# A change to a kernel

A Trainium2 kernel in raw Bass. Each change is traced through the code before it is run; then its result is given, and at the end why.

## The inputs

From the reference program:

~~~python
kernel_name = 'mk_decoder_postln_d1_seqx_r8_1fca56'
~~~

The reference program's inputs, by name, type and shape:

~~~text
x: float32 [32, 64, 512]
ctx_4096: float32 [32, 64, 512]
L0_attn_freqs_cos: float32 [1, 64]
L0_attn_freqs_sin: float32 [1, 64]
L0_attn_wq: float32 [4096, 512]
L0_attn_wk: float32 [1024, 512]
L0_attn_wv: float32 [1024, 512]
L0_attn_wo: float32 [512, 4096]
L0_attn_k_cache: float32 [128, 32, 8, 128]
L0_attn_v_cache: float32 [128, 32, 8, 128]
L0_attn_block_idx: int32 [16]
L0_xattn_Wq: float32 [512, 4096]
L0_xattn_bq: float32 [4096]
L0_xattn_Wkv: float32 [512, 2048]
L0_xattn_bkv: float32 [2048]
L0_xattn_Wo: float32 [4096, 512]
L0_xattn_bo: float32 [512]
L0_ffn_W: float32 [512, 512]
L0_ffn_b: float32 [512]
L0_ffn_A: float32 [8, 512, 16]
L0_ffn_B: float32 [8, 16, 512]
L0_ffn_p_scores: float32 [8]
~~~

## The kernel

This version passes the check below. Parts that the changes do not touch are left out, as marked.

~~~python
import concourse.bass as bass
from concourse import mybir
from contextlib import ExitStack
F32 = mybir.dt.float32
F32R = mybir.dt.float32r
I32 = mybir.dt.int32
U32 = mybir.dt.uint32
ALU = mybir.AluOpType
ACT = mybir.ActivationFunctionType
AX = mybir.AxisListType
D = 512
T = 2048
NT = T // 128
NC = D // 128
NH = 32
G = 8
HD = 128
KEYS = 576
HALF = KEYS // 2
SCALE = float(HD) ** -0.5
LN_EPS = 1e-5
E_R = 128
class Count:
    def __init__(self, h):
        self.h, self.n = h, 0
class Queue:
    def __init__(self):
        self.ops, self.seen = [], {}
    def wait(self, *tokens):
        for t in tokens:
            if t is None:
                continue
            if isinstance(t, list):
                self.wait(*t)
                continue
            c, v = t
            if self.seen.get(id(c), 0) < v:
                self.seen[id(c)] = v
                self.ops.append(lambda e, h=c.h, v=v: e.wait_ge(h, v))
    def do(self, fn, count=None, by=1):
        if count is None:
            self.ops.append(fn)
            return None
        self.ops.append(lambda e: fn(e).then_inc(count.h, by))
        count.n += by
        return (count, count.n)
    def run(self, e):
        for op in self.ops:
            op(e)
def decoder_kernel(nc, x, ctx_in, fcos, fsin, wq, wk, wv, wo, k_cache, v_cache, block_idx,
                   xWq, xbq, xWkv, xbkv, xWo, xbo, fW, fb, fA, fB, fp, out):
    with ExitStack() as top:
        pe, dve, act, pool, sp = Queue(), Queue(), Queue(), Queue(), Queue()
        def sem(name):
            return Count(top.enter_context(nc.semaphore(name)))
        def sb(name, shape, dt=F32, scope=top):
            return scope.enter_context(nc.sbuf_tensor(name, shape, dt))
        def pair(name, shape, scope=top):
            return sb(name + "h", shape, F32R, scope), sb(name + "l", shape, F32R, scope)
        def f(ap):
            return ap.bitcast(F32)
# ... lines 62 to 64 left out
        bank = [top.enter_context(nc.psum_tensor(f"bank{i}", [128, 512], F32)) for i in range(2)]
        big = [top.enter_context(nc.psum_tensor(f"big{i}", [128, 2, 512], F32)) for i in range(3)]
        ps_pt = [bank[0], bank[1]]
        ps_s = [big[0], big[1]]
        ps_o = big[2][:, 0, :]
        ps_m = big[2][:, 1, :]
        c_init = sem("c_init")
        c_x = [sem(f"c_x{i}") for i in range(4)]
# ... lines 73 to 87 left out
        c_ctx = [sem(f"c_ctx{i}") for i in range(2)]
        c_q = sem("c_q")
        c_qhi = sem("c_qhi")
        c_qlo = sem("c_qlo")
        c_s = sem("c_s")
        c_max = sem("c_max")
# ... lines 94 to 96 left out
        c_tr = sem("c_tr")
        c_phi = sem("c_phi")
        c_plo = sem("c_plo")
        c_pv = sem("c_pv")
        c_ohi = sem("c_ohi")
        c_olo = sem("c_olo")
        c_wo = sem("c_wo")
        c_add = sem("c_add")
# ... lines 105 to 126 left out
        for q in range(4):
            t_x.append(sp.do(lambda e, q=q: e.dma_start(
                xacc[:, 4 * q:4 * q + 4, :],
                xf[512 * q:512 * q + 512, :].rearrange("(t p) d -> p t d", p=128)), c_x[q], 16))
        def products(dst, terms, count, first=True, final=True):
            tok = None
            for i, (a, b) in enumerate(terms):
                end = i == len(terms) - 1
                tok = pe.do(lambda e, a=a, b=b, s=first and i == 0, z=final and end:
                            e.matmul(dst, a, b, start=s, stop=z), count if end else None)
            return tok
        def split3(ah, al, bh, bl):
            return [(ah, bh), (ah, bl), (al, bh)]
        def transposes(dst, srcs, count):
            tok = None
            for i, s in enumerate(srcs):
                tok = pe.do(lambda e, i=i, s=s: e.transpose(dst[:, 128 * i:128 * i + 128], s, ident[:, :]),
                            count if i == len(srcs) - 1 else None)
            return tok
        def hi_lo(src, hi, lo, t_src, t_free, c_hi, c_lo):
            act.wait(t_src, t_free)
            a = act.do(lambda e: e.activation(hi, src, ACT.Copy), c_hi)
            dve.wait(a)
            return dve.do(lambda e: e.tensor_tensor(lo, src, f(hi), ALU.subtract), c_lo)
        turn = {}
        def transposed_tile(tt, srcs, t_srcs, hT, lT, col, banks):
            k = turn.setdefault("x", 0)
            turn["x"] += 1
            dst = banks[k % len(banks)]
            pe.wait(t_srcs, t_id, turn.get(("x", k % len(banks))))
            t = transposes(dst, srcs, c_xtr)
            v = dst.rearrange("p (c t) -> p c t", c=NC)
            lo = hi_lo(v, hT[:, :, col:col + 128], lT[:, :, col:col + 128], t, None, c_xhi, c_xlo)
            turn[("x", k % len(banks))] = lo
            return t, lo
        def layernorm(tiles, t_in):
# ... lines 163 to 176 left out
            for tt in tiles:
                t = dve.do(lambda e, tt=tt: e.tensor_scalar(
                    xacc[:, tt, :], xacc[:, tt, :], mv[:, tt, 0:1], rstd[:, tt:tt + 1],
                    ALU.subtract, ALU.mult), c_ln)
            return t
        one = ExitStack()
# ... lines 183 to 193 left out
        P = sb("P", [128, 8, KEYS + 64], F32, one)
        pth, ptl = pair("pt", [128, 2, 512], one)
        qTh, qTl = pair("qT", [128, 2, 512], one)
        oh, ol = pair("oT", [128, 3, 512], one)
        cosb = sb("cosb", [128, 64], F32, one)
        sinb = sb("sinb", [128, 64], F32, one)
# ... lines 200 to 251 left out
        def load_raw(dst_view, src):
            s = raw_n[0] % 3
            raw_n[0] += 1
            sp.wait(raw_free[s])
            return s, sp.do(lambda e: e.dma_start(dst_view(raw[:, s, :]), src), c_raw[s], 16)
        def as_rows(r):
            return r
        def as_blocks(r):
            return r.rearrange("p (o d) -> p o d", d=128)
        m_free = [None]
        def weight(loaded, hi, lo, t_free):
            s, t_in = loaded
            pe.wait(t_in, t_id, m_free[0])
            t = transposes(ps_m, [raw[:, s, 128 * c:128 * c + 128] for c in range(4)], c_wtr)
            raw_free[s] = t
            lo_t = hi_lo(ps_m, hi, lo, t, t_free, c_whi, c_wlo)
            m_free[0] = lo_t
            return lo_t
        t_wq, t_wo, t_kT, t_v = {}, {}, {}, {}
        wq_done, wo_done = {}, {}
        k_done, v_done = {}, {}
        t_xT = [None] * 4
        state = {}
        def flat(ap):
            return ap.rearrange("p c d -> p (c d)")
        def gather(g, what, dst, src, count, t_free):
            pool.wait(t_idx, t_free)
            for b in range(4):
                t = pool.do(lambda e, b=b: e.indirect_dma_start(
                    dst[:, b, :], None, src, bass.IndirectOffsetOnAxis(ap=idx[:, g, b:b + 1].bitcast(U32), axis=0)),
                    count, 16)
            state[what] = t
        def task(kind, n):
            if kind == "wq":
                return ("wq", n, lambda: load_raw(as_rows, wq_v[n]))
            if kind == "wo":
                return ("wo", n, lambda: load_raw(as_blocks, wo_v[n]))
            if kind == "wk":
                return ("wk", n, lambda: load_raw(as_rows, wk_v[n]))
            if kind == "wv":
                return ("wv", n, lambda: load_raw(as_rows, wv_v[n]))
            return (kind, n, lambda: None)
        def run_task(kind, n, loaded):
            if kind == "wq":
                t_wq[n] = weight(loaded, flat(wqh[:, n % 4]), flat(wql[:, n % 4]), wq_done.get(n - 4))
            elif kind == "wo":
                t_wo[n] = weight(loaded, woh[:, n % 3], wol[:, n % 3], wo_done.get(n - 3))
            elif kind in ("wk", "wv"):
                state[kind] = weight(loaded, flat(wkvh[:, :, :]), flat(wkvl[:, :, :]), state.get("wkv_done"))
            elif kind == "gk":
                gather(n, "gk", rkv, kc_v, c_gk, state.get("rkv_done"))
            elif kind == "gv":
                gather(n, "gv", rkv, vc_v, c_gv, state.get("rkv_done"))
            elif kind == "rot":
                b = n % 2
                dve.wait(state["gk"], t_rot, state.get("krot_done"))
                src = rkv[:, :, :].rearrange("p b (d o) -> p b d o", o=2)
                dst = krot[:, :, :].rearrange("p b (d o) -> p b d o", o=2)
# ... lines 310 to 317 left out
                dve.do(lambda e: e.tensor_tensor(dst[:, :, :, 0], dst[:, :, :, 0], src[:, :, :, 1], ALU.add), c_kvd)
                t = dve.do(lambda e: e.tensor_tensor(dst[:, :, :, 1], dst[:, :, :, 1], src[:, :, :, 0], ALU.subtract),
                           c_kvd)
                state["rot"] = t
                state["rkv_done"] = t
            elif kind == "kT":
                b = n % 2
                pe.wait(state["rot"], t_id, m_free[0])
                t = transposes(ps_m, [krot[:, j, :] for j in range(4)], c_kv)
                state["krot_done"] = t
                t_kT[n] = m_free[0] = hi_lo(ps_m, kTh[:, b, 0:512], kTl[:, b, 0:512], t, k_done.get(n - 2),
                                            c_kva, c_kvd)
            elif kind == "kn":
                b = n % 2
                pe.wait(state["wk"], m_free[0], t_xT[0])
                terms = []
                for c in range(NC):
                    terms += split3(wkvh[:, c, :], wkvl[:, c, :], xTh[:, c, 0:64], xTl[:, c, 0:64])
                t = products(ps_m[:, 0:64], terms, c_kv)
                state["wkv_done"] = t
                act.wait(t, t_rot, k_done.get(n - 2))
                hi, lo = kTh[:, b, 512:576], kTl[:, b, 512:576]
                a = act.do(lambda e: e.activation(hi, ps_m[:, 0:64], ACT.Identity, scale=cs2[:, 0:1]), c_kva)
                dve.wait(a)
                m_free[0] = dve.do(lambda e: e.scalar_tensor_tensor(
                    lo, ps_m[:, 0:64], cs2[:, 0:1], f(hi), ALU.mult, ALU.subtract), c_kvd)
                state["kn"] = m_free[0]
            elif kind == "vn":
                b = n % 2
                pe.wait(state["wv"], m_free[0], t_xT[0])
                terms = []
                for c in range(NC):
                    terms += split3(xTh[:, c, 0:64], xTl[:, c, 0:64], wkvh[:, c, :], wkvl[:, c, :])
                t = products(ps_m[0:64, 0:128], terms, c_kv)
                state["wkv_done"] = t
                act.wait(t, v_done.get(n - 2), t_v4)
                act.do(lambda e: e.activation(v4a[0:64, b, :], ps_m[0:64, 0:128], ACT.Copy))
                a = act.do(lambda e: e.activation(v4b[0:64, b, :], ps_m[0:64, 0:128], ACT.Copy), c_kva)
                dve.wait(a, state.get("vn"))
                m_free[0] = d = dve.do(lambda e: e.tensor_tensor(
                    vtmp[:, :], ps_m[0:64, 0:128], f(v4b[0:64, b, :]), ALU.subtract), c_kvd)
                sp.wait(d, v_done.get(n - 2))
                state["vn"] = sp.do(lambda e: e.dma_start(f(v4a[64:128, b, :]), f(vtmp[:, :])), c_vn, 16)
            elif kind == "vs":
                b = n % 2
                act.wait(state["gv"], v_done.get(n - 2))
                a = act.do(lambda e: e.activation(vh[:, b], rkv[:, :, :], ACT.Copy), c_kva)
                pool.wait(a)
                t = pool.do(lambda e: e.tensor_tensor(vl[:, b], rkv[:, :, :], f(vh[:, b]), ALU.subtract), c_kvp)
                state["rkv_done"] = t
                t_v[n] = [t]
        run_task("gk", 0, None)
        banks = [bank[0][:, :], bank[1][:, :], ps_o, big[0][:, 0, :], big[0][:, 1, :], big[1][:, 0, :]]
        pre = [task(*a) for a in (("wk", 0), ("wq", 0), ("wq", 1))]
        loads = [p[2]() for p in pre]
        for q in range(4):
            for tt in range(4 * q, 4 * q + 4):
                _, t_xT[q] = transposed_tile(tt, [xacc[:, tt, 128 * c:128 * c + 128] for c in range(NC)],
                                             t_x[q], xTh, xTl, 128 * tt, banks)
        t_pro = t_xT[3]
        run_task("wk", 0, loads[0])
        run_task("rot", 0, None)
        run_task("kn", 0, None)
        run_task("kT", 0, None)
        run_task("wq", 0, loads[1])
        run_task("wq", 1, loads[2])
        run_task("gv", 0, None)
        run_task("wv", 0, task("wv", 0)[2]())
        run_task("vn", 0, None)
        run_task("vs", 0, None)
        plan = {}
        for g in range(G):
            s = 16 * g
            plan[s] = [("wo", 4 * g)]
            plan[s + 1] = [("wo", 4 * g + 1)]
            plan[s + 2] = [("wq", 4 * g + 2)]
            plan[s + 3] = [("wq", 4 * g + 3)]
            plan[s + 8] = [("wo", 4 * g + 2)]
            plan[s + 9] = [("wo", 4 * g + 3)]
            if g + 1 < G:
                plan[s + 4] = [("gk", g + 1), ("wk", g + 1)]
                plan[s + 5] = [("rot", g + 1), ("kn", g + 1), ("gv", g + 1)]
                plan[s + 6] = [("kT", g + 1)]
                plan[s + 7] = [("vs", g + 1)]
                plan[s + 10] = [("wv", g + 1)]
                plan[s + 11] = [("vn", g + 1)]
                plan[s + 12] = [("wq", 4 * g + 4)]
                plan[s + 13] = [("wq", 4 * g + 5)]
        order = [(s, a) for s in sorted(plan) for a in plan[s]]
        queue = [(s, task(*a)) for s, a in order]
        pending = {}
        nxt = [0]
        def prefetch(upto):
            while nxt[0] < len(queue) and queue[nxt[0]][0] <= upto:
                s, (kind, n, load) = queue[nxt[0]]
                pending[(kind, n)] = load()
                nxt[0] += 1
        UNITS = 128
        t_q, t_s, t_max, t_exp, t_rec, t_p = {}, {}, {}, {}, {}, {}
        t_tr, t_plo, t_pv, t_olo, t_wod = {}, {}, {}, {}, {}
        t_addx = [t_pro] * NT
        def head(u):
            return 2 * (u // 8) + u % 2
        def qg(u):
            return (u % 8) // 2
        def q_pe(u):
            h, c0 = head(u), 512 * qg(u)
            pe.wait(t_wq[h], t_xT[qg(u)], m_free[0])
            terms = []
            for c in range(NC):
                terms += split3(wqh[:, h % 4, c, :], wql[:, h % 4, c, :],
                                xTh[:, c, c0:c0 + 512], xTl[:, c, c0:c0 + 512])
            t = products(ps_m, terms, c_q)
            wq_done[h] = t
            t_q[u] = hi_lo(ps_m, qTh[:, u % 2], qTl[:, u % 2], t, t_s.get(4 * (u - 2) + 3), c_qhi, c_qlo)
            m_free[0] = t_q[u]
        def s_pe(u, t):
            i, b = 4 * u + t, (head(u) // 4) % 2
            pe.wait(t_q[u], t_kT[head(u) // 4], state.get("kn"), t_exp.get(i - 2))
            a, z = 128 * t, 128 * t + 128
            dst = ps_s[i % 2]
            terms = split3(qTh[:, u % 2, a:z], qTl[:, u % 2, a:z], kTh[:, b], kTl[:, b])
            for n, (l, r) in enumerate(terms):
                for k in range(2):
                    last = n == 2 and k == 1
                    tok = pe.do(lambda e, l=l, r=r, k=k, n=n: e.matmul(
                        dst[:, k, 0:HALF], l, r[:, HALF * k:HALF * k + HALF], start=n == 0, stop=n == 2),
                        c_s if last else None)
            t_s[i] = tok
            k_done[head(u) // 4] = tok
        def s_max(u, t):
            i = 4 * u + t
            dve.wait(t_s[i])
            t_max[i] = dve.do(lambda e: e.tensor_reduce(
                nmx[:, i % 8:i % 8 + 1], ps_s[i % 2][:, :, 0:HALF], AX.XY, ALU.max, negate=True), c_max)
        def s_exp(u, t):
            i = 4 * u + t
            act.wait(t_max[i], t_tr.get(5 * (u - 2) + 4))
            t_exp[i] = act.do(lambda e: e.activation(
                P[:, i % 8, 0:KEYS].rearrange("p (k n) -> p k n", k=2), ps_s[i % 2][:, :, 0:HALF], ACT.Exp,
                bias=nmx[:, i % 8:i % 8 + 1], scale=1.0, accum_out=rsum[:, i % 8:i % 8 + 1]), c_exp)
        def s_norm(u, t):
            i = 4 * u + t
            dve.wait(t_exp[i])
            t_rec[i] = dve.do(lambda e: e.reciprocal(rrec[:, i % 8:i % 8 + 1], rsum[:, i % 8:i % 8 + 1]), c_rec)
            pool.wait(t_rec[i])
            d = pool.do(lambda e: e.tensor_scalar(
                P[:, i % 8, KEYS:KEYS + 64], P[:, i % 8, 512:KEYS], rrec[:, i % 8:i % 8 + 1], 1.0,
                ALU.mult, ALU.mult), c_p)
            pool.wait(d)
            t_p[i] = pool.do(lambda e: e.tensor_scalar(
                P[:, i % 8, 0:KEYS], P[:, i % 8, 0:KEYS], rrec[:, i % 8:i % 8 + 1], 1.0, ALU.mult, ALU.mult), c_p)
        def tr_pe(u, j):
            k = 5 * u + j
            pe.wait(t_p[4 * u + 3], t_plo.get(k - 2))
            srcs = []
            for t in range(4):
                r = P[:, (4 * u + t) % 8, :]
                srcs.append(r[:, 128 * j:128 * j + 128])
            t_tr[k] = transposes(ps_pt[k % 2], srcs, c_tr)
        def tr_out(u, j):
            k = 5 * u + j
            t_plo[k] = hi_lo(ps_pt[k % 2][:, :], pth[:, k % 2], ptl[:, k % 2], t_tr[k], t_pv.get(k - 2),
                             c_phi, c_plo)
        def pv_pe(u, j):
            k, g = 5 * u + j, head(u) // 4
            b = g % 2
            pe.wait(t_plo[k], t_v[g], state.get("vn"))
            if j == 0:
                pe.wait(t_olo.get(u - 1))
            h, l = pth[:, k % 2], ptl[:, k % 2]
            if j < 4:
                terms = [(vh[:, b, j], h), (vl[:, b, j], h), (vh[:, b, j], l)]
            else:
                terms = [(v4a[:, b], h), (v4b[:, b], l)]
            t_pv[k] = products(ps_o, terms, c_pv, first=j == 0, final=j == 4)
            v_done[g] = t_pv[k]
            if j == 4:
                t_olo[u] = hi_lo(ps_o, oh[:, u % 3], ol[:, u % 3], t_pv[k], t_wod.get(u - 3), c_ohi, c_olo)
        def wo_pe(u, t):
            a, z, tt = 128 * t, 128 * t + 128, 4 * qg(u) + t
            pe.wait(t_olo[u], t_wo[head(u - 1)], t_wo[head(u)], m_free[0])
            terms = []
            for w in (u - 1, u):
                h = head(w)
                terms += split3(oh[:, w % 3, a:z], ol[:, w % 3, a:z], woh[:, h % 3], wol[:, h % 3])
            tok = products(ps_m, terms, c_wo)
            for w in (u - 1, u):
                t_wod[w] = tok
                wo_done[head(w)] = tok
            dve.wait(tok, t_addx[tt])
            m_free[0] = t_addx[tt] = dve.do(lambda e: e.tensor_tensor(
                xacc[:, tt, :], ps_m, xacc[:, tt, :], ALU.add), c_add)
        def score(u, t):
            if 0 <= u < UNITS:
                s_pe(u, t)
                s_max(u, t)
                s_exp(u, t)
        def norm(u, t):
            if 0 <= u < UNITS:
                s_norm(u, t)
        def turned(u, j):
            if 0 <= u < UNITS:
                tr_pe(u, j)
                tr_out(u, j)
        def value(u, j):
            if 0 <= u < UNITS:
                pv_pe(u, j)
        def project(u):
            if 0 <= u < UNITS:
                q_pe(u)
        def wo_steps(u, half):
            w = u - 1 if half == 0 else u - 2
            if w >= 1 and w % 2 == 1 and w < UNITS:
                return [(w, 2 * half), (w, 2 * half + 1)]
            return []
        def wo_run(lst, i):
            if i < len(lst):
                wo_pe(*lst[i])
        prefetch(1)
        project(0)
        for u in range(-1, UNITS + 2):
            todo = wo_steps(u, 0) + wo_steps(u, 1)
            prefetch(u + 2)
            score(u + 1, 0)
            turned(u, 0)
            norm(u + 1, 0)
            turned(u, 1)
            score(u + 1, 1)
            value(u, 0)
            wo_run(todo, 0)
            turned(u, 2)
            norm(u + 1, 1)
            score(u + 1, 2)
            value(u, 1)
            turned(u, 3)
            norm(u + 1, 2)
            score(u + 1, 3)
            value(u, 2)
            wo_run(todo, 1)
            turned(u, 4)
            norm(u + 1, 3)
            value(u, 3)
            project(u + 2)
            value(u, 4)
            for kind, n in plan.get(u, []):
                run_task(kind, n, pending.pop((kind, n)))
        def barrier():
            toks = [(c, c.n) for c in counts if c.n]
            for e in (pe, dve, act, pool, sp):
                e.wait(toks)
        counts = ([c_init, c_cst, c_xtr, c_xhi, c_xlo, c_gk, c_gv, c_wtr, c_whi, c_wlo, c_kv, c_kvd, c_kva, c_kvp, c_vn,
                   c_q, c_qhi, c_qlo, c_s, c_max, c_exp, c_rec, c_p, c_tr, c_phi, c_plo, c_pv, c_ohi, c_olo,
                   c_wo, c_add, c_ln, c_lna, c_bo, c_sub, c_sum, c_ff, c_ffa, c_ffd] + c_raw + c_x + c_ctx)
        barrier()
        one.close()
        two = ExitStack()
        HT = NT // 2
        x2h, x2l = pair("x2T", [128, NC, 1024], two)
        cth, ctl = pair("ctT", [128, NC, 1024], two)
        wh, wl = pair("xw", [128, 6, 512], two)
        uh, ul = pair("xwo", [128, 4, 512], two)
        raw2 = sb("raw2", [128, 4, 512], F32, two)
        rawc = sb("rawc", [128, 2, 512], F32, two)
        kh, kl = pair("xk", [128, 1024], two)
        v2h, v2l = pair("xv", [128, HT, 128], two)
        q2h, q2l = pair("xq", [128, 2, 8, 128], two)
        P2 = sb("P2", [128, 2, 512], F32, two)
        p2h, p2l = pair("xp", [128, 512], two)
        o2h, o2l = pair("xo", [128, 2, 2, 512], two)
        bob = sb("bob", [128, 512], F32, two)
        mx2 = sb("mx2", [128, 2, 8], F32, two)
        sm2 = sb("sm2", [128, 2, 8], F32, two)
        ps_q = [big[0][:, 0, :], big[0][:, 1, :]]
        ps_sc = bank[0]
        ps_tp = bank[1]
        ps_ov = [big[1][:, 0, :], big[1][:, 1, :]]
        ps_w = [big[2][:, 0, :], big[2][:, 1, :]]
        sp.do(lambda e: e.dma_start(bob[:, :], xbo.rearrange("(a d) -> a d", a=1).to_broadcast([128, 512])),
              c_cst, 16)
        sp.do(lambda e: e.dma_start(raw2[0:32, 3, 0:128], xbq.rearrange("(h d) -> h d", d=128)), c_cst, 16)
        t_b = sp.do(lambda e: e.dma_start(raw2[32:48, 3, 0:128], xbkv.rearrange("(h d) -> h d", d=128)), c_cst, 16)
        pe.wait(t_b)
        t = pe.do(lambda e: e.transpose(ps_sc[:, 0:48], raw2[0:48, 3, 0:128], ident[0:48, 0:48]), c_xtr)
        dve.wait(t)
        t_bqk = dve.do(lambda e: e.tensor_copy(bqk[:, :], ps_sc[:, 0:48]), c_kvd)
        raw2_free = [None, None, None, t]
        raw2_n = [0]
        def load2(src, blocks):
            s = raw2_n[0] % 4
            raw2_n[0] += 1
            sp.wait(raw2_free[s])
            dst = raw2[:, s, :].rearrange("p (o d) -> p o d", d=128) if blocks else raw2[:, s, :]
            return s, sp.do(lambda e: e.dma_start(dst, src), c_raw[s], 16)
        wq2_v = xWq.rearrange("(c p) (h d) -> h p c d", p=128, d=128)
        wkv2_v = xWkv.rearrange("(c p) (h d) -> h p c d", p=128, d=128)
        wo2_v = xWo.rearrange("(h p) n -> h p n", p=128)
        t_w, w_done = {}, {}
        def weight2(key, loaded, hi, lo, slot):
            s, t_in = loaded
            act.wait(t_in, w_done.get(slot))
            a = act.do(lambda e: e.activation(hi, raw2[:, s, :], ACT.Copy), c_whi)
            pool.wait(a)
            t_w[key] = raw2_free[s] = pool.do(lambda e: e.tensor_tensor(
                lo, raw2[:, s, :], f(hi), ALU.subtract), c_wlo)
        def w_slot(kind, n):
            if kind == "wk":
                return ("w", 0)
            if kind == "wv":
                return ("w", 1)
            if kind == "wq":
                return ("w", 2 + n % 4)
            return ("u", n % 4)
        def w_load(kind, n):
            if kind == "wk":
                return load2(wkv2_v[n], True)
            if kind == "wv":
                return load2(wkv2_v[G + n], True)
            if kind == "wq":
                return load2(wq2_v[n], True)
            return load2(wo2_v[n], False)
        def w_make(th, kind, n, loaded):
            which, s = w_slot(kind, n)
            hi, lo = (wh[:, s], wl[:, s]) if which == "w" else (uh[:, s], ul[:, s])
            weight2((th, kind, n), loaded, hi, lo, (which, s))
        def w_at(kind, n, c):
            _, s = w_slot(kind, n)
            return wh[:, s, 128 * c:128 * c + 128], wl[:, s, 128 * c:128 * c + 128]
        need = []
        for th in range(2):
            for g in range(G):
                need += [(th, "wk", g), (th, "wq", 4 * g), (th, "wq", 4 * g + 1), (th, "wv", g),
                         (th, "wo", 4 * g), (th, "wo", 4 * g + 1), (th, "wq", 4 * g + 2), (th, "wq", 4 * g + 3),
                         (th, "wo", 4 * g + 2), (th, "wo", 4 * g + 3)]
        fetched = []
        at = [0, 0]
        def w_fetch(n):
            while at[0] < min(n, len(need)):
                fetched.append(w_load(*need[at[0]][1:]))
                at[0] += 1
        def w_next(n):
            for _ in range(n):
                if at[1] < len(need):
                    w_fetch(at[1] + 3)
                    th, kind, k = need[at[1]]
                    w_make(th, kind, k, fetched[at[1]])
                    at[1] += 1
# ... lines 665 to 675 left out
        def ctx_tile(tt, cols):
            s = tt % 2
            sp.wait(rawc_free[s])
            t_in = sp.do(lambda e: e.dma_start(rawc[:, s, :], cf[128 * tt:128 * tt + 128, :]), c_ctx[s], 16)
            t, lo = transposed_tile(tt, [rawc[:, s, 128 * c:128 * c + 128] for c in range(NC)], t_in,
                                    cth, ctl, cols, xbanks)
            rawc_free[s] = t
            t_ct[tt] = lo
        def x2_tile(tt, cols, t_in):
            t, lo = transposed_tile(tt, [xacc[:, tt, 128 * c:128 * c + 128] for c in range(NC)], t_in,
                                    x2h, x2l, cols, xbanks)
            t_x2[tt] = lo
            pool.wait(t, t_b)
            t_addx[tt] = pool.do(lambda e: e.tensor_tensor(xacc[:, tt, :], xacc[:, tt, :], bob[:, :], ALU.add), c_bo)
        xbanks = [ps_tp[:, :], ps_w[0], ps_w[1], ps_ov[0], ps_ov[1]]
        for k in list(turn):
# ... lines 692 to 695 left out
        def rows2(th, s):
            return list(range(HT * th + 4 * s, HT * th + 4 * s + 4))
        def qproj(n):
            th, g, p, s = units[n]
            pe.wait([t_x2[t] for t in rows2(th, s)], t_bqk)
            for j in range(2):
                h = 4 * g + 2 * p + j
                b = q_turn[0] % 2
                q_turn[0] += 1
                pe.wait(t_w[(th, "wq", h)], q_free[b])
                terms = []
                for c in range(NC):
                    terms += split3(*w_at("wq", h, c), x2h[:, c, 512 * s:512 * s + 512],
                                    x2l[:, c, 512 * s:512 * s + 512])
                t = products(ps_q[b], terms, c_q)
                w_done[w_slot("wq", h)] = t
                hi, lo = q2h[:, n % 2, :, 64 * j:64 * j + 64], q2l[:, n % 2, :, 64 * j:64 * j + 64]
                src = ps_q[b].rearrange("p (b i) -> p b i", i=64)
                act.wait(t, qslot_free[n % 2])
                a = act.do(lambda e, hi=hi, src=src, h=h: e.activation(
                    hi, src, ACT.Identity, bias=bqk[:, h:h + 1]), c_qhi)
                dve.wait(a)
                q_free[b] = t2_q[n] = dve.do(lambda e, hi=hi, lo=lo, src=src, h=h: e.scalar_tensor_tensor(
                    lo, src, bqk[:, h:h + 1], f(hi), ALU.add, ALU.subtract), c_qlo)
        def kproj(th, g):
            for s in range(2):
                b = q_turn[0] % 2
                q_turn[0] += 1
                pe.wait(t_w[(th, "wk", g)], [t_ct[t] for t in rows2(th, s)], q_free[b], t_bqk)
                terms = []
                for c in range(NC):
                    terms += split3(*w_at("wk", g, c), cth[:, c, 512 * s:512 * s + 512],
                                    ctl[:, c, 512 * s:512 * s + 512])
                t = products(ps_q[b], terms, c_kv)
                w_done[w_slot("wk", g)] = t
                hi, lo = kh[:, 512 * s:512 * s + 512], kl[:, 512 * s:512 * s + 512]
# ... lines 732 to 735 left out
                q_free[b] = dve.do(lambda e, hi=hi, lo=lo, b=b: e.scalar_tensor_tensor(
                    lo, ps_q[b], bqk[:, 32 + g:33 + g], f(hi), ALU.add, ALU.subtract), c_kvd)
            t2_k[(th, g)] = q_free[b]
        def vproj(th, g):
            for s in range(2):
                b = q_turn[0] % 2
                q_turn[0] += 1
                pe.wait(t_w[(th, "wv", g)], [t_ct[t] for t in rows2(th, s)], q_free[b])
                for i in range(4):
                    a0 = 512 * s + 128 * i
                    terms = []
                    for c in range(NC):
                        terms += split3(cth[:, c, a0:a0 + 128], ctl[:, c, a0:a0 + 128], *w_at("wv", g, c))
                    t = products(ps_q[b][:, 128 * i:128 * i + 128], terms, c_kv)
                w_done[w_slot("wv", g)] = t
                q_free[b] = hi_lo(ps_q[b], flat(v2h[:, 4 * s:4 * s + 4, :]), flat(v2l[:, 4 * s:4 * s + 4, :]),
                                  t, v_free[0], c_kva, c_kvd)
            t2_v[(th, g)] = q_free[b]
        def scores2(n):
            th, g, p, s = units[n]
            pe.wait(t2_q[n], t2_k[(th, g)], sc_free[0])
            for b in range(8):
                qa = [v[:, n % 2, b, :] for v in (q2h, q2l)]
                a0 = 512 * s + 64 * b
                t = products(ps_sc[:, 64 * b:64 * b + 64],
                             split3(qa[0], qa[1], kh[:, a0:a0 + 64], kl[:, a0:a0 + 64]), c_s)
            qslot_free[n % 2] = t
# ... lines 763 to 769 left out
            sc_free[0] = d = dve.do(lambda e: e.tensor_tensor(
                pv, sv, mx2[:, i, :].unsqueeze(2).to_broadcast([128, 8, 64]), ALU.subtract), c_sub)
            act.wait(d)
            x_ = act.do(lambda e: e.activation(P2[:, i, :], P2[:, i, :], ACT.Exp, scale=SCALE), c_exp)
            return x_
        def softmax2(n, x_):
            i = n % 2
            pv = P2[:, i, :].rearrange("p (b k) -> p b k", k=64)
            dve.wait(x_)
            a = dve.do(lambda e: e.tensor_reduce(sm2[:, i, :], pv, AX.X, ALU.add), c_sum)
            dve.wait(a)
            a = dve.do(lambda e: e.reciprocal(sm2[:, i, :], sm2[:, i, :]), c_rec)
            pool.wait(a)
            return pool.do(lambda e: e.tensor_tensor(
                pv, pv, sm2[:, i, :].unsqueeze(2).to_broadcast([128, 8, 64]), ALU.mult), c_p)
        def turn2(n, t_in):
            i = n % 2
            pe.wait(t_in, tp_free[0])
            t = transposes(ps_tp, [P2[:, i, 128 * b:128 * b + 128] for b in range(4)], c_tr)
            s2_free[i] = t
            tp_free[0] = hi_lo(ps_tp[:, :], p2h[:, :], p2l[:, :], t, p2_free[0], c_phi, c_plo)
            return tp_free[0]
        def values2(n, t_in):
            th, g, p, s = units[n]
            pe.wait(t_in, t2_v[(th, g)], ov_free[0], ov_free[1])
            for bp in range(4):
                for par in range(2):
                    r = slice(64 * par, 64 * par + 64)
                    cc = slice(128 * bp, 128 * bp + 128)
                    t = products(ps_ov[par][:, cc],
                                 split3(v2h[r, 4 * s + bp, :], v2l[r, 4 * s + bp, :], p2h[r, cc], p2l[r, cc]), c_pv)
            p2_free[0] = t
# ... lines 802 to 805 left out
            for par in range(2):
                views = []
                for j in range(2):
# ... lines 809 to 811 left out
                    views.append((src, hi, lo))
                    a = act.do(lambda e, hi=hi, src=src: e.activation(hi, src, ACT.Identity, bias=bv), c_ohi)
                dve.wait(a)
                for src, hi, lo in views:
                    ov_free[par] = dve.do(lambda e, hi=hi, lo=lo, src=src: e.scalar_tensor_tensor(
                        lo, src, bv, f(hi), ALU.add, ALU.subtract), c_olo)
            t2_o[n] = ov_free[1]
        def wo2(n, tiles):
# ... lines 820 to 822 left out
            for t in tiles:
# ... lines 824 to 826 left out
                hs = (4 * g + 2 * p, 4 * g + 2 * p + 1)
                pe.wait(t2_o[n], [t_w[(th, "wo", h)] for h in hs], w_free[b])
                terms = []
                for j, h in enumerate(hs):
                    terms += split3(o2h[:, n % 2, j, 128 * t:128 * t + 128], o2l[:, n % 2, j, 128 * t:128 * t + 128],
                                    uh[:, h % 4], ul[:, h % 4])
                tok = products(ps_w[b], terms, c_wo)
                for h in hs:
                    w_done[w_slot("wo", h)] = tok
                oslot_free[n % 2] = tok
                dve.wait(tok, t_addx[tt])
                w_free[b] = t_addx[tt] = dve.do(lambda e, b=b, tt=tt: e.tensor_tensor(
                    xacc[:, tt, :], ps_w[b], xacc[:, tt, :], ALU.add), c_add)
        t_ln = [layernorm(list(range(4 * q, 4 * q + 4)), [t_addx[t] for t in range(4 * q, 4 * q + 4)])
                for q in range(4)]
        for th in range(2):
# ... lines 843 to 853 left out
            for n in range(base, base + 32):
                _, g, p, s = units[n]
                x_ = scores2(n)
                more = n + 1 < base + 32
                fresh = more and units[n + 1][1] != g
                if (p, s) in ((0, 0), (0, 1), (1, 0)):
                    w_next({(0, 0): 3, (0, 1): 2, (1, 0): 2}[(p, s)])
                else:
                    w_next(3)
                wo2(n - 1 if n > base else -1, (0,))
                t_p2 = softmax2(n, x_)
                if more:
                    qproj(n + 1)
                wo2(n - 1 if n > base else -1, (1,))
                t_t2 = turn2(n, t_p2)
                if fresh:
                    kproj(th, units[n + 1][1])
                wo2(n - 1 if n > base else -1, (2, 3))
                values2(n, t_t2)
                if fresh:
                    vproj(th, units[n + 1][1])
            wo2(base + 31, (0, 1, 2, 3))
            for k in list(turn):
                if isinstance(k, tuple):
                    turn[k] = [(c, c.n) for c in (c_olo, c_add, c_plo)]
        barrier()
        two.close()
# ... lines 881 to 913 left out
        act.wait(t_f)
        a = act.do(lambda e: e.activation(flat(fah[:, :, :]), flat(rawa[:, :, :]), ACT.Copy), c_ffa)
        dve.wait(a)
        dve.do(lambda e: e.tensor_tensor(flat(fal[:, :, :]), flat(rawa[:, :, :]), f(flat(fah[:, :, :])), ALU.subtract),
               c_ffd)
        a = act.do(lambda e: e.activation(fbh[:, :], rawb[:, :], ACT.Copy), c_ffa)
        dve.wait(a)
        t_fab = dve.do(lambda e: e.tensor_tensor(fbl[:, :], rawb[:, :], f(fbh[:, :]), ALU.subtract), c_ffd)
        t_ln3 = [layernorm(list(range(4 * q, 4 * q + 4)), [t_addx[t] for t in range(4 * q, 4 * q + 4)])
                 for q in range(4)]
        t_x3 = [None] * NT
        for tt in range(NT):
# ... lines 926 to 934 left out
        for q in range(4):
            c0 = 512 * q
            pe.wait([t_x3[t] for t in range(4 * q, 4 * q + 4)], t_fab, t_fw, u_free)
            terms = []
            for c in range(NC):
                terms += split3(fah[:, c, :], fal[:, c, :], x3h[:, c, c0:c0 + 512], x3l[:, c, c0:c0 + 512])
            t = products(ps_u, terms, c_ff)
            act.wait(t, uslot)
            a = act.do(lambda e: e.activation(uTh[:, :], ps_u, ACT.Identity, scale=pcol[:, 0:1]), c_ffa)
            dve.wait(a)
            u_free = dve.do(lambda e: e.scalar_tensor_tensor(
                uTl[:, :], ps_u, pcol[:, 0:1], f(uTh[:, :]), ALU.mult, ALU.subtract), c_ffd)
            for i in range(4):
                tt = 4 * q + i
                b = tt % 2
                s = slice(128 * tt, 128 * tt + 128)
                us = slice(128 * i, 128 * i + 128)
                pe.wait(z_free[b])
                terms = []
                for c in range(NC):
                    terms += split3(x3h[:, c, s], x3l[:, c, s], fwh[:, c, :], fwl[:, c, :])
                t_z = products(ps_z[b], terms, c_ff)
                pe.wait(u_free, mm_free[b])
                t_m = products(ps_mm[b], split3(uTh[:, us], uTl[:, us], fbh[:, :], fbl[:, :]), c_ff)
                uslot = t_m
                dve.wait(t_z, t_zs[b])
# ... lines 961 to 984 left out
                dve.wait(d, t_x3[tt])
                t_zs[b] = t_addx[tt] = dve.do(lambda e, b=b, tt=tt: e.tensor_tensor(
                    xacc[:, tt, :], xacc[:, tt, :], z[:, b, :], ALU.add), c_add)
            t_l = layernorm(list(range(4 * q, 4 * q + 4)), [t_addx[4 * q + 3]])
            sp.wait(t_l)
            t_out = sp.do(lambda e, c0=c0, q=q: e.dma_start(
# ... lines 991 to 995 left out
        def _(e):
            sp.run(e)
        @block.gpsimd
        def _(e):
            pool.run(e)
        @block.scalar
        def _(e):
            act.run(e)
        @block.vector
        def _(e):
            dve.run(e)
        @block.tensor
        def _(e):
            pe.run(e)
_INS = ['x', 'ctx_4096', 'L0_attn_freqs_cos', 'L0_attn_freqs_sin', 'L0_attn_wq', 'L0_attn_wk', 'L0_attn_wv',
        'L0_attn_wo', 'L0_attn_k_cache', 'L0_attn_v_cache', 'L0_attn_block_idx', 'L0_xattn_Wq', 'L0_xattn_bq',
        'L0_xattn_Wkv', 'L0_xattn_bkv', 'L0_xattn_Wo', 'L0_xattn_bo', 'L0_ffn_W', 'L0_ffn_b', 'L0_ffn_A',
        'L0_ffn_B', 'L0_ffn_p_scores']
def kernel(**inputs):
    import numpy as np
    import concourse.bacc as bacc
    from concourse.bass_utils import run_bass_kernel_spmd as run
    nc = bacc.Bacc("TRN2", target_bir_lowering=False, num_devices=1)
    arrays, args = {}, []
    for name in _INS:
        a = np.ascontiguousarray(inputs[name])
        arrays[f"in_{name}"] = a
        args.append(nc.dram_tensor(f"in_{name}", a.shape, mybir.dt.from_np(a.dtype), kind="ExternalInput").ap())
    o = nc.dram_tensor("out_0", (32, 64, 512), F32, kind="ExternalOutput").ap()
# ... lines 1025 to 1028 left out
~~~

## The check

Each version is built for the chip and then run in the instruction-level simulator with its race detector on. The run must end, and the outputs must be finite and agree with the reference within bounds. A version can fail by a data race, a semaphore race, a deadlock, NaN or inf, wrong values, a read of memory that it has not written, or a refusal by the build. The simulator fills memory that was never written with NaN and refuses most reads of bytes that still belong to an earlier tile. The race detector takes semaphore waits and drains, with what follows from them, as order. Queue order serves between TensorE's matmuls and transposes, except in the row-tile case below; on another engine it does not order a compute instruction's write after an earlier compute instruction's read, whatever the distance. It also counts as data races, when nothing orders them, two engines on one PSUM bank and 32-partition quadrant, reads included; two matmuls from different row tiles of one tiling mode into one bank and quadrant; and two Pool instructions in which different Q7 cores both read or both write the same 16 partitions, the cores being counted from each operand's start partition. A wait on an engine's compute instruction covers its earlier compute instructions. Most reads of SBUF or PSUM bytes last written under another tensor's name are refused, padding included.

## Change 1, to the kernel above

~~~diff
--- before.py
+++ after.py
@@ -413,23 +413,29 @@
                 pending[(kind, n)] = load()
                 nxt[0] += 1
         UNITS = 128
-        t_q, t_s, t_max, t_exp, t_rec, t_p = {}, {}, {}, {}, {}, {}
+        t_qp, t_q, t_s, t_max, t_exp, t_rec, t_p = {}, {}, {}, {}, {}, {}, {}
+        t_phi = {}
         t_tr, t_plo, t_pv, t_olo, t_wod = {}, {}, {}, {}, {}
         t_addx = [t_pro] * NT
+        t_wop = {}
         def head(u):
             return 2 * (u // 8) + u % 2
         def qg(u):
             return (u % 8) // 2
-        def q_pe(u):
+        def q_pe(u, part):
             h, c0 = head(u), 512 * qg(u)
-            pe.wait(t_wq[h], t_xT[qg(u)], m_free[0])
+            if part == 0:
+                pe.wait(t_wq[h], t_xT[qg(u)], m_free[0])
             terms = []
             for c in range(NC):
                 terms += split3(wqh[:, h % 4, c, :], wql[:, h % 4, c, :],
                                 xTh[:, c, c0:c0 + 512], xTl[:, c, c0:c0 + 512])
-            t = products(ps_m, terms, c_q)
-            wq_done[h] = t
-            t_q[u] = hi_lo(ps_m, qTh[:, u % 2], qTl[:, u % 2], t, t_s.get(4 * (u - 2) + 3), c_qhi, c_qlo)
+            if part == 0:
+                products(ps_m, terms[:8], None, final=False)
+            else:
+                wq_done[h] = t_qp[u] = products(ps_m, terms[8:], c_q, first=False)
+        def q_out(u):
+            t_q[u] = hi_lo(ps_m, qTh[:, u % 2], qTl[:, u % 2], t_qp[u], t_s.get(4 * (u - 2) + 3), c_qhi, c_qlo)
             m_free[0] = t_q[u]
         def s_pe(u, t):
             i, b = 4 * u + t, (head(u) // 4) % 2
@@ -475,10 +481,15 @@
                 r = P[:, (4 * u + t) % 8, :]
                 srcs.append(r[:, 128 * j:128 * j + 128])
             t_tr[k] = transposes(ps_pt[k % 2], srcs, c_tr)
-        def tr_out(u, j):
+        def tr_hi(u, j):
             k = 5 * u + j
-            t_plo[k] = hi_lo(ps_pt[k % 2][:, :], pth[:, k % 2], ptl[:, k % 2], t_tr[k], t_pv.get(k - 2),
-                             c_phi, c_plo)
+            act.wait(t_tr[k], t_pv.get(k - 2))
+            t_phi[k] = act.do(lambda e: e.activation(pth[:, k % 2], ps_pt[k % 2][:, :], ACT.Copy), c_phi)
+        def tr_lo(u, j):
+            k = 5 * u + j
+            dve.wait(t_phi[k])
+            t_plo[k] = dve.do(lambda e: e.tensor_tensor(
+                ptl[:, k % 2], ps_pt[k % 2][:, :], f(pth[:, k % 2]), ALU.subtract), c_plo)
         def pv_pe(u, j):
             k, g = 5 * u + j, head(u) // 4
             b = g % 2
@@ -492,8 +503,8 @@
                 terms = [(v4a[:, b], h), (v4b[:, b], l)]
             t_pv[k] = products(ps_o, terms, c_pv, first=j == 0, final=j == 4)
             v_done[g] = t_pv[k]
-            if j == 4:
-                t_olo[u] = hi_lo(ps_o, oh[:, u % 3], ol[:, u % 3], t_pv[k], t_wod.get(u - 3), c_ohi, c_olo)
+        def o_out(u):
+            t_olo[u] = hi_lo(ps_o, oh[:, u % 3], ol[:, u % 3], t_pv[5 * u + 4], t_wod.get(u - 3), c_ohi, c_olo)
         def wo_pe(u, t):
             a, z, tt = 128 * t, 128 * t + 128, 4 * qg(u) + t
             pe.wait(t_olo[u], t_wo[head(u - 1)], t_wo[head(u)], m_free[0])
@@ -505,63 +516,108 @@
             for w in (u - 1, u):
                 t_wod[w] = tok
                 wo_done[head(w)] = tok
-            dve.wait(tok, t_addx[tt])
+            t_wop[tt] = tok
+        def wo_add(u, t):
+            tt = 4 * qg(u) + t
+            dve.wait(t_wop[tt], t_addx[tt])
             m_free[0] = t_addx[tt] = dve.do(lambda e: e.tensor_tensor(
                 xacc[:, tt, :], ps_m, xacc[:, tt, :], ALU.add), c_add)
-        def score(u, t):
-            if 0 <= u < UNITS:
-                s_pe(u, t)
-                s_max(u, t)
-                s_exp(u, t)
-        def norm(u, t):
-            if 0 <= u < UNITS:
-                s_norm(u, t)
-        def turned(u, j):
-            if 0 <= u < UNITS:
-                tr_pe(u, j)
-                tr_out(u, j)
-        def value(u, j):
-            if 0 <= u < UNITS:
-                pv_pe(u, j)
-        def project(u):
-            if 0 <= u < UNITS:
-                q_pe(u)
-        def wo_steps(u, half):
-            w = u - 1 if half == 0 else u - 2
-            if w >= 1 and w % 2 == 1 and w < UNITS:
-                return [(w, 2 * half), (w, 2 * half + 1)]
-            return []
-        def wo_run(lst, i):
-            if i < len(lst):
-                wo_pe(*lst[i])
+        def wo_steps(u):
+            w, half = (u - 1, 0) if u % 2 == 0 else (u - 2, 1)
+            return [(w, 2 * half), (w, 2 * half + 1)] if 1 <= w < UNITS else []
+        def real(u):
+            return 0 <= u < UNITS
         prefetch(1)
-        project(0)
+        for u in range(3):
+            q_pe(u, 0)
+            q_pe(u, 1)
+            if u < 2:
+                q_out(u)
         for u in range(-1, UNITS + 2):
-            todo = wo_steps(u, 0) + wo_steps(u, 1)
+            nxt_, cur = real(u + 1), real(u)
+            todo = wo_steps(u)
             prefetch(u + 2)
-            score(u + 1, 0)
-            turned(u, 0)
-            norm(u + 1, 0)
-            turned(u, 1)
-            score(u + 1, 1)
-            value(u, 0)
-            wo_run(todo, 0)
-            turned(u, 2)
-            norm(u + 1, 1)
-            score(u + 1, 2)
-            value(u, 1)
-            turned(u, 3)
-            norm(u + 1, 2)
-            score(u + 1, 3)
-            value(u, 2)
-            wo_run(todo, 1)
-            turned(u, 4)
-            norm(u + 1, 3)
-            value(u, 3)
-            project(u + 2)
-            value(u, 4)
+            if nxt_:
+                s_pe(u + 1, 0)
+            if real(u + 2):
+                q_out(u + 2)
+            if cur:
+                tr_hi(u, 1)
+            if nxt_:
+                s_max(u + 1, 0)
+            if cur:
+                tr_lo(u, 1)
+            if nxt_:
+                s_exp(u + 1, 0)
+            if cur:
+                pv_pe(u, 0)
+            if todo:
+                wo_pe(*todo[0])
+            if nxt_:
+                s_norm(u + 1, 0)
+            if cur:
+                tr_pe(u, 2)
+            if todo:
+                wo_add(*todo[0])
+            if nxt_:
+                s_pe(u + 1, 1)
+            if cur:
+                tr_hi(u, 2)
+            if nxt_:
+                s_max(u + 1, 1)
+            if cur:
+                tr_lo(u, 2)
+            if nxt_:
+                s_exp(u + 1, 1)
+            if cur:
+                pv_pe(u, 1)
+                tr_pe(u, 3)
+            if todo:
+                wo_pe(*todo[1])
+            if nxt_:
+                s_norm(u + 1, 1)
+            if cur:
+                tr_hi(u, 3)
+                tr_lo(u, 3)
+            if nxt_:
+                s_pe(u + 1, 2)
+            if todo:
+                wo_add(*todo[1])
+            if nxt_:
+                s_max(u + 1, 2)
+                s_exp(u + 1, 2)
+            if cur:
+                pv_pe(u, 2)
+                tr_pe(u, 4)
+            if nxt_:
+                s_norm(u + 1, 2)
+            if cur:
+                tr_hi(u, 4)
+                tr_lo(u, 4)
+            if nxt_:
+                s_pe(u + 1, 3)
+                s_max(u + 1, 3)
+                s_exp(u + 1, 3)
             for kind, n in plan.get(u, []):
                 run_task(kind, n, pending.pop((kind, n)))
+            if cur:
+                pv_pe(u, 3)
+            if nxt_:
+                s_norm(u + 1, 3)
+            if cur:
+                pv_pe(u, 4)
+            if real(u + 3) and u >= 0:
+                q_pe(u + 3, 0)
+            if cur:
+                o_out(u)
+            if nxt_:
+                tr_pe(u + 1, 0)
+                tr_hi(u + 1, 0)
+                tr_lo(u + 1, 0)
+            if real(u + 3) and u >= 0:
+                q_pe(u + 3, 1)
+            if nxt_:
+                tr_pe(u + 1, 1)
         def barrier():
             toks = [(c, c.n) for c in counts if c.n]
             for e in (pe, dve, act, pool, sp):
~~~

### Trace

1. The diff, hunk by hunk.
- Hunk 1: `q_pe` is split into part 0 (`terms[:8]`, opens the group in `ps_m`, `count` None) and part 1 (`terms[8:]`, `first=False`, `c_q`). The `hi_lo` into `qTh/qTl[:, u % 2]` moves to `q_out`, which sets `m_free[0]`. New dicts are `t_qp`, `t_phi`, `t_wop`.
- Hunk 2: `tr_out` is split into `tr_hi` (ACT, `c_phi`) and `tr_lo` (DVE, `c_plo`), on `ps_pt[k % 2]`, `pth`, `ptl`.
- Hunk 3: the evacuation of `ps_o` into `oh/ol[:, u % 3]` moves to `o_out`.
- Hunk 4: the add from `ps_m` into `xacc` moves to `wo_add`. `wo_steps` is rewritten. The prologue projects units 0, 1, 2 and evacuates 0 and 1. The loop is reordered, with the `plan` tasks ahead of `pv_pe(u, 3)` and `q_pe(u + 3, ·)` at the end of a trip.

2. Do the split helpers keep their waits? `tr_hi` waits on `t_tr[k], t_pv.get(k - 2)` and `tr_lo` on `t_phi[k]`, as `hi_lo` did. In `products`, `count if end else None` with `count` None gives `pe.do(fn, None)`, which is legal. Part 0 sets `start` on term 0 and no `stop`; part 1 sets `stop` on term 11. Between the parts the PE runs `tr_pe(u + 1, 0)` with k = 5(u+1) into `bank[0]` or `bank[1]`, a different bank from `ps_m = big[2][:, 1, :]`, so the written-bits of the open group stay intact.

3. Does `wo_steps` give the same work? Even u gives w = u−1, half 0; odd u gives w = u−2, half 1. At u=2: (1,0),(1,1). At u=3: (1,2),(1,3). At u=128: (127,0),(127,1). At u=129: (127,2),(127,3). At u = −1, 0, 1 the w is −3, −1, −1, so the list is empty. These equal the old lists. Each `wo_add` precedes the next `wo_pe` and sets `m_free[0]`, on which that `wo_pe` waits.

4. Do all dictionary keys exist when read?
- `t_wq[head(u + 3)]`: head(0..7) is 0,1,0,1,…; head(8)=2 is needed at u=5, and `plan[2]`, `plan[3]` build wq 2 and 3. head(16)=4 at u=13 comes from `plan[12]`. head(17)=5 at u=14 comes from `plan[13]`.
- `t_wo[0]`, `t_wo[1]` are built at u=0 and 1, and first read at u=2.
- `t_tr[5u + 1]` for `tr_hi(u, 1)` comes from `tr_pe(u + 1, 1)` of the trip before, starting at u=−1.
- `t_kT[1]` is set at u=6 and read by `s_pe(16, 0)` at u=15.
No key is missing in these cases, so program generation reaches the simulator.

5. The prologue, by hand. `q_pe(0, 0)` waits on `m_free[0]`, the token of task `"vn"`. `q_out(0)` sets `m_free[0] = t_q[0]`, `q_pe(1, 0)` waits on it, and `q_out(1)` sets `t_q[1]`. `q_pe(2, 0)` waits on `t_q[1]`, and `q_pe(2, 1)` yields `t_qp[2]`. The PE writes of `ps_m` are all ordered. The projection of unit 2 is left in `ps_m` until trip u=−1, where no `plan` entry and no `todo` touches that bank before `q_out(u + 2)`.

6. Which unit does that `q_out` evacuate? At u=−1, `q_out(u + 2)` is `q_out(1)`, not `q_out(2)`. Unit 1 was already evacuated in the prologue. The call waits on `t_qp[1]` and `t_s.get(4 * (1 - 2) + 3)`, which is `t_s.get(-1)`, None. ACT has already waited on `t_qp[1]`, so `Queue.wait` finds `seen` at that value and emits nothing. The ACT queue therefore holds the first `activation(qTh[:, 1], ps_m, ACT.Copy)` and directly after it a second identical one, with no wait between them.

7. What is that second copy ordered against?
- The DVE instruction of the first `q_out(1)`, `tensor_tensor(lo, src, f(hi), ALU.subtract)`, reads `ps_m` and `qTh[:, 1]` after the first copy. ACT never waits on `c_qlo` for it. The second copy writes `qTh[:, 1]` and reads `ps_m` with no order to that DVE read.
- The PE matmuls of `q_pe(2, 0)` and `q_pe(2, 1)` write `ps_m` after `t_q[1]`. ACT's last wait on `c_q` is `t_qp[1]`, one increment below `t_qp[2]`, so its read of `ps_m` is unordered with those writes.
The Trainium skill, page "PSUM — Partial Sum Buffer", states that two engines on one bank and quadrant at once raise a collision, reads included. All 128 partitions of `big[2][:, 1, :]` are involved. No later wait can order these pairs, since the second copy has no wait in front of it on any schedule. This is a data race in the first trip of the loop.

8. Could a semaphore fault come earlier? `c_qhi` is incremented only by ACT, in queue order, and `c_qlo` only by DVE. The extra increments raise `count.n` consistently, and `t_q[1]` is replaced by the newer token. Every wait names a token issued earlier in program order, so no cycle forms. Neither a semaphore race nor a deadlock follows from these lines.

9. The steady state, briefly. At u=0, `q_out(2)` waits on `t_qp[2]` and on `t_s[3]`, set at u=−1, which frees `qTh[:, 0]`. Task wo 0 then waits on `m_free[0] = t_q[2]`, and `q_pe(3, 0)` waits on that task's token. At u=1, `q_out(3)` waits on `t_s[7]` and precedes every other user of `ps_m`. At u=124, `q_pe(127, ·)` runs, and `q_out(127)` follows at u=125. `s_exp(u + 1, 0)` overwrites `P` of unit u−1 behind `t_tr.get(5 * (u - 1) + 4)`, set a trip earlier. `pv_pe(u, 0)` waits on `t_olo[u - 1]` from `o_out`. `tr_pe` waits on `t_plo.get(k - 2)`; for `tr_pe(u + 1, 1)` that is k−2 = 5u+4, already set by `tr_lo(u, 4)`. These chains hold.

10. The moved `plan` tasks now read `v_done` before `pv_pe(u, 3)`. Task vs(1) at u=7 writes slot 1; vs(2) at u=23 waits on `v_done[0]`, final since u=15. Weight slots: wq 6 at u=18 waits on `wq_done[2]`, final at u=11; wo 4 at u=16 reuses slot 1 behind `wo_done[1]`, final at u=9. Those waits cover the last readers. The declarations of several semaphores and tiles are left out and are not needed here.

11. Weighing. The only fault found is the repeated `q_out(1)` at u=−1. It is certain on every schedule, because the second copy has no wait in front of it that covers the pairs of step 7, and it comes at the start of the main loop. A corrupted `qT` for unit 1 would give wrong values, but only at the final comparison. `ps_m` and `qTh[:, 1]` are both written before the repeated read, so an unwritten read is not met. The run is expected to stop on a data race at the second copy out of `ps_m`.

Verdict before the run: it fails with a data race (chance of passing: 3 in 100).

### Result

The version failed with a data race.

~~~text
RaceCondition: Single-core race (core 0)
WRITE(qTh) without proper synchronization with prior op WRITE(qTh) which is Activation instruction #27, but this WRITE is only synchronized with Activation instructions through #26.
Prior Instruction I-3579 : ACT Activation wait:S[c_q]>=2 out=[dt.float32r@qTh_set+512:[[1024, 128], [1, 512]]] in=[dt.float32@big2_set+512:[[1024, 128], [1, 512]], 0, 1, 0] func=ActivationFunctionType.Copy  update:S[c_qhi]++1
Current Instruction I-3580 : ACT Activation out=[dt.float32r@qTh_set+512:[[1024, 128], [1, 512]]] in=[dt.float32@big2_set+512:[[1024, 128], [1, 512]], 0, 1, 0] func=ActivationFunctionType.Copy  update:S[c_qhi]++1
~~~

## Trying a fix

Steps 6 and 7 found it: I-3579, waiting for c_q>=2, is the prologue's `q_out(1)` copy; I-3580, without a wait, is its repeat, so ACT order reaches #26, not #27. The repair must skip that call at u=-1, keeping unit 2 in `ps_m` for u=0.

~~~diff
--- before.py
+++ after.py
@@ -540,5 +540,5 @@
             if nxt_:
                 s_pe(u + 1, 0)
-            if real(u + 2):
+            if real(u + 2) and u >= 0:
                 q_out(u + 2)
             if cur:
~~~

With the guard, units 0 and 1 are evacuated once in the prologue and units 2 to 127 once each from u=0 on. `q_out(2)` waits for `t_qp[2]` and `t_s[3]`, and `q_pe(3, 0)` follows through `m_free[0]`. The patch adds no count and no space. The reordered loop has not yet run past its first trip, so a hidden fault there is the remaining risk; the printed slot waits hold when traced. Chance of passing: 88 in 100.

The patched version passed the check.

The pass confirms that skipping the repeated `q_out(1)` cures the fault for the check, and that the reordered loop behind it holds there; the patched version was not run on a chip. The guard adds no wait and gives up no part of the change, since `q_out(2)` still follows at u=0. No other printed place repeats an evacuation.

## Why change 1 failed

The rule comes from the message: for the check, two ACT writes to the same bytes need a wait that covers the first, or a drain, between them. In the kernel above, each rewrite of a `qTh` slot waited on `t_s.get(4 * (u - 2) + 3)`, which follows `t_q[u - 2]` and so the earlier copy. The repeat, which could also have copied unit 2's projection (not run), had no such token.

On a chip. This kernel was not run on a chip.

The trace in hindsight. Step 6 decided it. Step 7 listed the pairs against DVE and PE but not the write-after-write on ACT itself, which is the pair the message reports; the pairs it listed were not reported, and the run stopped with this one message. They all come from the repeated call, so the patched version lacks them. The projection of unit 2 in the prologue (step 5) stays, and `q_out(2)` evacuates it at u=0, as step 9 traced. Step 10 set the left-out declarations aside and rested nothing on them.

To carry over, for the check. When a stage is split into produce and evacuate halves and the pipeline offsets move, list by hand which unit each half handles in the prologue and in the first trip, and check that every unit is evacuated exactly once. A wait helper that skips tokens already seen can leave a repeated call with no wait at all.
